# A change to a kernel

A Trainium2 kernel in raw Bass. Each change is traced through the code before it is run; then its result is given, and at the end why.

## The inputs

The reference program's inputs, by name, type and shape:

~~~text
x: float32 [32, 128, 128]
ctx_1024: float32 [32, 128, 128]
mask_BxS2_if1: int32 [32, 128]
L0_attn_W_in: float32 [128, 512]
L0_attn_conv_w: float32 [256, 1, 4]
L0_attn_conv_b: float32 [256]
L0_attn_W_x: float32 [256, 96]
L0_attn_W_dt: float32 [64, 256]
L0_attn_b_dt: float32 [256]
L0_attn_W_out: float32 [256, 128]
L0_attn_A_log: float32 [256, 16]
L0_attn_D: float32 [256]
L0_xattn_Wq: float32 [128, 128]
L0_xattn_Wk: float32 [128, 128]
L0_xattn_Wv: float32 [128, 128]
L0_xattn_Wo: float32 [128, 128]
L0_xattn_bo: float32 [128]
L0_ffn_gate_w: float32 [8, 128]
L0_ffn_w1: float32 [8, 512, 128]
L0_ffn_w2: float32 [8, 128, 512]
L0_ffn_w3: float32 [8, 512, 128]
~~~

## The kernel

This version passes the check below. Parts that the changes do not touch are left out, as marked.

~~~python
import concourse.bass as bass
from concourse import mybir
from contextlib import ExitStack
F32 = mybir.dt.float32
BF16 = mybir.dt.bfloat16
I32 = mybir.dt.int32
U32 = mybir.dt.uint32
ALU = mybir.AluOpType
ACT = mybir.ActivationFunctionType
AX = mybir.AxisListType
P = 128
B, L, D = 32, 128, 128
S = 4
G = B // S
T = S * L
DIN, NST, DTR, KCONV = 256, 16, 64, 4
H, HD = 16, 8
AHEAD = 3
E, F = 8, 512
FC = F // P
STRIDE = B * L + P
NT = (2 * B * L + E * (P - 1)) // P + 1
NT += -NT % 8
ROW = D + 2
EPS = 1e-5
NEG = -1e30
RESET = 1e25
ROUTER_LINKS, GAPS, CHOSEN = 24, 7, 11
def build(nc, a, out):
    ctx = ExitStack()
    with ctx:
        def sb(name, shape, dt=F32):
            return ctx.enter_context(nc.sbuf_tensor(name, shape, dt))
        def sem(name):
            return ctx.enter_context(nc.semaphore(name))
        ident = sb("ident", [P, P])
# ... lines 37 to 56 left out
        woT = sb("woT", [P, P])
# ... lines 58 to 90 left out
        sx = sb("sx", [P, S, D])
        stats = sb("stats", [P, S, 6])
        mv = sb("mv", [P, S, 2])
        lnv = sb("lnv", [P, S])
        rstd = sb("rstd", [P, S])
        x1 = sb("x1", [P, S, D])
        x1b = sb("x1b", [P, S, D])
# ... lines 98 to 117 left out
        aoT = sb("aoT", [P, T])
        x1T = aoT
        x2 = sb("x2", [P, S, ROW])
# ... lines 121 to 162 left out
        gT = delta[:, :, :].rearrange("p b (c n) -> p b c n", c=FC)
        ys = aoT[:, 0:4 * D].rearrange("p (b d) -> p b d", b=4)
        spare = sb("spare", [P, 8])
        place = sb("place", [P, 8])
        dest = sb("dest", [P, 8], I32)
        yk = [x[:, :, :].rearrange("p k (s d) -> p (k s) d", s=S) for x in (du, u, sres, zabs)]
        acc = (sx, pT[:, 0])
        fstats = pT[:, 1, 0, 0:2 * S * 6].rearrange("p (b s k) -> p b s k", b=2, k=6)
        fmv = pT[:, 1, 1, 0:2 * S * 2].rearrange("p (b s k) -> p b s k", b=2, k=2)
        frstd = pT[:, 1, 2, 0:2 * S].rearrange("p (b s) -> p b s", b=2)
        fin = (x1, x1b)
        bank = [ctx.enter_context(nc.psum_tensor(f"bank{i}", [P, 512], F32)) for i in (0, 1)]
        quad = ctx.enter_context(nc.psum_tensor("quad", [P, 4, 512], F32))
        bank += [quad[:, i] for i in range(4)]
        pair = ctx.enter_context(nc.psum_tensor("pair", [P, 2, 512], F32))
        bank += [pair[:, i] for i in range(2)]
        bank = [b if i > 1 else b[:, :] for i, b in enumerate(bank)]
        y_ps = quad[:, 2:4]
        xg = nc.dram_tensor("xg", (E * STRIDE + P, ROW), F32, kind="Internal").ap()
        y2 = nc.dram_tensor("y2", (2 * B * L + (NT + 1) * P, D), F32, kind="Internal").ap()
# ... lines 183 to 186 left out
        b_ps b_sb bu_sb a_ps h_sb c_ps hc_sb y_sum yg_sb o_ps
        ln_sum ln_stat ln_var ln_log ln_rstd x1_sb x1b_sb ln_part x1T_ps x1T_sb cT_ps cT_sb proj_ps v_ps v_sb rot_sb qk_sb k_heads_sb
        pad_sb mask_sb s_ps s_neg p_sb rden_sb v_zero rden_wide_sb pT_ps pT_sb pT3_sb pv_ps rdenT_ps rdenT_sb aoT_sb wo_ps
        x2_sb x2T_ps x2T_sb lg_ps route gexp_sb rank_ps pos_sb scat x2_sent
        tail tail_store table_sb table_link
        xs_load0 xs_load1 xs_load2 xs_load3 xsT_ps xsT_sb up_ps silu_sb gate_sb gT_ps gT_sb y_ps_s y_sb place_sb dest_sb y_out0 y_out1 y_out2 y_out3
# ... lines 193 to 199 left out
        W_LOADS, W_LATER = [], []
        def load(dst, src):
            W_LOADS.append((dst, src))
        def load_later(dst, src):
            W_LATER.append((dst, src))
# ... lines 205 to 214 left out
        load(d_col[:, :], a["D"])
        for dst, n in ((wqT, "WqT"), (wqrT, "WqrT"), (wkT, "WkT"), (wkrT, "WkrT"), (wvT, "WvT"), (woT, "WoT")):
            load_later(dst[:, :], a[n])
        load_later(bo_b[:, :], a["bo"].partition_broadcast(P))
        load_later(rope[:, :, :], a["rope"])
        load_later(gate_wT[:, :], a["gate_wT"])
        NW, NL = len(W_LOADS), len(W_LATER)
        def early(eng, which):
            for n in which.split():
                eng.sem_inc(s[n], 16 if n in ("fin_store0", "fin_store1") else 1)
        def plain(eng):
            eng.sem_inc(s["passed"], 1)
        @block.sync
        def _(sp):
            early(sp, "fin_store0 fin_store1")
            sp.dma_start(xn[:, :, :], xr[0]).then_inc(s["x_load"], 16)
            for dst, src in W_LOADS[::2]:
                sp.dma_start(dst, src).then_inc(s["w_load"], 16)
            for dst, src in W_LATER:
                sp.dma_start(dst, src).then_inc(s["w_later"], 16)
            def group_in(g, dst, src, count):
                sp.dma_start(dst[:, :, :], src[bass.ds(g, 1)].rearrange("g t s d -> (g t) s d")).then_inc(s[count], 16)
            def mask_in(g):
                sp.dma_start(mask_b[:, :], mr[bass.ds(g, 1)].rearrange("a t -> (a t)").partition_broadcast(P)).then_inc(s["mask_load"], 16)
            group_in(0, cn, cr, "ctx_load")
            mask_in(0)
            for dst, src in ((w1, a["w1T"]), (w3, a["w3T"])):
                sp.dma_start(dst[:, :, :], src).then_inc(s["w13_load"], 16)
            with sp.Fori(0, G - 1) as g:
                sp.wait_ge(s["cT_ps"], g + 1)
                plain(sp)
                group_in(g + 1, cn, cr, "ctx_load")
                sp.wait_ge(s["ln_sum"], 1 + g * 2 + 1)
                plain(sp)
                group_in(g + 1, xn, xr, "x_load")
                sp.wait_ge(s["pad_sb"], 1 + g + 1)
                plain(sp)
                mask_in(g + 1)
            sp.wait_ge(s["pv_ps"], G * S)
            sp.dma_start(w2, a["w2T"]).then_inc(s["w2_load"], 16)
            sp.wait_ge(s["tail"], 1)
            for e in range(E):
                r = sp.value_load(tail_i[0:1, e:e + 1], min_val=0, max_val=E * STRIDE - P)
                sp.dma_start(xg[bass.ds(r, P), :], zrow[:, :]).then_inc(s["tail_store"], 16)
            sp.dma_start(xg[E * STRIDE:, :], zrow[:, :]).then_inc(s["tail_store"], 16)
            sp.wait_ge(s["table_sb"], 1)
            sp.wait_ge(s["scat"], G * 2 * S * 16)
            sp.wait_ge(s["tail_store"], (E + 1) * 16)
            def rows_in(j, b):
                r = sp.value_load(table[0:1, 1, bass.ds(j, 1)], min_val=0, max_val=E * STRIDE)
                sp.dma_start(xs[:, b, :], xg[bass.ds(r, P), :]).then_inc(s[f"xs_load{b}"], 16)
            for j in range(4):
                rows_in(j, j)
            for j in range(3):
                sp.wait_ge(s["xsT_ps"], 1 + j + 1)
                sp.wait_ge(s["dest_sb"], j + 1)
                rows_in(j + 4, j)
            with sp.Fori(0, NT // 4) as it:
                for b in range(4):
                    j = it * 4 + b
                    sp.wait_ge(s["xsT_ps"], 1 + j + 4)
                    plain(sp)
                    sp.wait_ge(s["dest_sb"], j + 4)
                    plain(sp)
                    rows_in(j + 7, (b + 3) % 4)
            def results_in(g, b):
                sp.dma_start(yk[b].rearrange("p (s k) d -> p s (k d)", k=2), y2r[bass.ds(g, 1)].rearrange("g t s d -> (g t) s d")).then_inc(s[f"yk_load{b}"], 16)
            def store(g, b):
                for n in ("fin_sb", "fin_rest"):
                    sp.wait_ge(s[n], (g + 1) * (S // 2))
                    if not isinstance(g, int):
                        plain(sp)
                sp.dma_start(outr[bass.ds(g, 1)].rearrange("g t s d -> (g t) s d"), fin[b][:, :, :]).then_inc(s[f"fin_store{b}"], 16)
            for b in range(4):
# ... lines 289 to 300 left out
        def _(pool):
# ... lines 302 to 304 left out
            def link(ins):
                cs[0] += 1
                ins.then_inc(s["pool_const"], 1)
                pool.wait_ge(s["pool_const"], cs[0])
            link(g_.memset(ident[:, :], 0.0))
            link(g_.affine_select(out=ident[:, :], in_=ident[:, :], compare_op=ALU.not_equal, fill=1.0, base=0,
                                  pattern=[[-1, P]], channel_multiplier=1))
            link(g_.memset(causal[:, :], 0.0))
# ... lines 313 to 330 left out
            def work(g):
                pool.wait_ge(s["softp"], g + 1)
                pool.wait_ge(s["a_ps"], 1 + g * 2 * NST)
                g_.tensor_tensor(delta[:, :, :], zpos[:, :, :], zabs[:, :, :], ALU.add).then_inc(s["delta_sb"], 1)
                pool.wait_ge(s["delta_sb"], 1 + g + 1)
                g_.tensor_tensor(du[:, :, :], delta[:, :, :], u[:, :, :], ALU.mult).then_inc(s["du_sb"], 1)
                pool.wait_ge(s["du_sb"], g + 1)
                plain(pool)
                for h in range(2):
                    last = g_.memset(delta[:, h, :].rearrange("p (s t) -> p s t", s=S)[:, :, 0:1], RESET)
                    last.then_inc(s["delta_set"], 1)
                for n in range(NST):
                    pool.wait_ge(s["b_sb"], 1 + g * NST + n + 1)
                    pool.wait_ge(s["h_sb"], 1 + g * 2 * NST + max(0, 2 * n - 4))
                    g_.tensor_tensor(bu[:, n % 3], du[:, :, :], b_row[:, n % AHEAD, :].unsqueeze(1).broadcast_to((P, 2, T)),
                                     ALU.mult).then_inc(s["bu_sb"], 1)
                pool.wait_ge(s["hc_sb"], 1 + g * NST + NST)
                plain(pool)
                g_.memset(hst[:, 0:2], 0.0).then_inc(s["v_zero"], 1)
                pool.wait_ge(s["mask_load"], g * 16 + 16)
                plain(pool)
                g_.tensor_scalar(pad[:, :], mask_b[:, :], 0.0, NEG, ALU.is_equal, ALU.mult).then_inc(s["pad_sb"], 1)
                pool.wait_ge(s["pad_sb"], 1 + g + 1)
                pool.wait_ge(s["s_ps"], 1 + g * 16)
                g_.tensor_tensor(mbias[:, :, :], pad[:, :].rearrange("p (s t) -> p s t", s=S),
                                 causal[:, :].unsqueeze(1).broadcast_to((P, S, L)), ALU.add).then_inc(s["mask_sb"], 1)
                for i in (1, 0):
                    pool.wait_ge(s["rot_sb"], g * 4 + 4 - 2 * i)
                    g_.tensor_tensor(qk[:, i, :], rot[:, 2 * i, :], rot[:, 2 * i + 1, :], ALU.add).then_inc(s["qk_sb"], 1)
                pool.wait_ge(s["x1_sb"], g * S + S)
                pool.wait_ge(s["ln_sum"], 1 + g * 2)
                g_.tensor_tensor(x1b[:, :, :], x1[:, :, :], bo_b[:, :].unsqueeze(1).broadcast_to((P, S, D)), ALU.add).then_inc(s["x1b_sb"], 1)
            def scatter(g):
                pool.wait_ge(s["pos_sb"], 1 + g + 1)
                plain(pool)
                for t in range(S):
                    for k in range(2):
                        pool.indirect_dma_start(xg[:, :], bass.IndirectOffsetOnAxis(ap=pos[:, t, k:k + 1], axis=0),
                                                x2[:, t, :], None).then_inc(s["scat"], 16)
                pool.wait_ge(s["scat"], (g + 1) * 2 * S * 16)
                pool.sem_inc(s["x2_sent"], 1)
            pool.wait_ge(s["w_later"], 16 * NL)
            work(0)
            with pool.Fori(1, G) as g:
                work(g)
                scatter(g - 1)
            scatter(G - 1)
            with pool.Fori(0, NT // 8) as it:
                for b in range(8):
                    pool.wait_ge(s["y_sb"], 1 + it * 8 + b + 1)
                    plain(pool)
                    pool.indirect_dma_start(y2[:, :], bass.IndirectOffsetOnAxis(ap=dest[:, b:b + 1], axis=0),
                                            ys[:, b % 4, :], None).then_inc(s[f"y_out{b % 4}"], 16)
            with pool.Fori(0, G // 2) as it:
                for b in range(2):
                    pool.wait_ge(s["f_rstd"], 2 * it + b + 1)
                    plain(pool)
                    pool.wait_ge(s[f"fin_store{b}"], 16 + it * 16)
                    plain(pool)
                    for t in range(S // 2, S):
                        g_.tensor_scalar(fin[b][:, t, :], acc[b][:, t, :], fmv[:, b, t, 0:1], frstd[:, b, t:t + 1],
                                         ALU.subtract, ALU.mult).then_inc(s["fin_rest"], 1)
        @block.scalar
        def _(act):
            A = nc.scalar.activation
# ... lines 396 to 402 left out
            def x_in(m):
                act.wait_ge(s["xT_ps"], m + 1)
                A(xT[:, :, KCONV - 1:], bank[7].rearrange("p (s t) -> p s t", s=S), ACT.Copy).then_inc(s["xT_sb"], 1)
            def silus(m):
                nc.scalar.preload_act_table_set("silu_and_others")
                for h in range(2):
                    act.wait_ge(s["conv_ps"], m * 2 + h + 1)
                    A(u[:, h, :], bank[h], ACT.Silu, bias=conv_b[:, h:h + 1]).then_inc(s["u_sb"], 1)
                for h in range(2):
                    act.wait_ge(s["res_ps"], m * 2 + h + 1)
                    A(sres[:, h, :], bank[6 + h], ACT.Silu).then_inc(s["sres_sb"], 1)
                nc.scalar.preload_act_table_set("natural_log_exp_and_others")
            def bc_hi(m):
                act.wait_ge(s["bc_ps"], m + 1)
                A(bc3[:, :], bank[0][0:96, :], ACT.Copy).then_inc(s["bc_hi"], 1)
                act.wait_ge(s["dtl_ps"], m + 1)
                A(dtl[:, :], bank[1][0:DTR, :], ACT.Copy).then_inc(s["dtl_sb"], 1)
            def bc_middle(m):
                act.wait_ge(s["bc_res1"], m + 1)
                A(bc_mid[:, :], bc_rest[:, :], ACT.Copy).then_inc(s["bc_mid_s"], 1)
            def step_parts(m, h):
                act.wait_ge(s["delta_sb"], 1 + m)
                act.wait_ge(s["z_ps"], m * 2 + h + 1)
                A(zabs[:, h, :], bank[1], ACT.Abs, bias=b_dt[:, h:h + 1]).then_inc(s["zabs_sb"], 1)
                A(zpos[:, h, :], bank[1], ACT.Relu, bias=b_dt[:, h:h + 1]).then_inc(s["zabs_sb"], 1)
            def step_exp(m):
                act.wait_ge(s["zabs_sb"], m * 4 + 4)
                A(zabs[:, :, :], zabs[:, :, :], ACT.Exp, scale=-1.0).then_inc(s["zexp_sb"], 1)
            def step_log(m):
                act.wait_ge(s["zexp_sb"], m + 1)
                A(zabs[:, :, :], zabs[:, :, :], ACT.Ln, bias=one_col[:, :]).then_inc(s["softp"], 1)
            def b_out(m, n):
                act.wait_ge(s["b_ps"], m * NST + n + 1)
                act.wait_ge(s["bu_sb"], 1 + m * NST + max(0, n - AHEAD + 1))
                A(b_row[:, n % AHEAD, :], bank[n % 2], ACT.Copy).then_inc(s["b_sb"], 1)
            def decay(m, n):
                for h in range(2):
                    act.wait_ge(s["h_sb"], 1 + m * 2 * NST + max(0, 2 * n + h - 1))
                    A(bank[6 + h], delta[:, h, :], ACT.Exp, scale=a_neg[:, h, n:n + 1]).then_inc(s["a_ps"], 1)
            def scan_start(m):
                for n in range(AHEAD - 1):
                    b_out(m, n)
                act.wait_ge(s["delta_set"], m * 2 + 2)
                decay(m, 0)
            def group(g, last):
# ... lines 448 to 451 left out
                def ln_scale(k):
                    act.wait_ge(s["ln_var"], g * 2 + k + 1)
                    A(lnv[:, :], mv[:, :, 1], ACT.Ln, bias=eps_col[:, :]).then_inc(s["ln_log"], 1)
                    act.wait_ge(s["ln_log"], g * 2 + k + 1)
                    A(rstd[:, :], lnv[:, :], ACT.Exp, scale=-0.5).then_inc(s["ln_rstd"], 1)
                def exps(t, k):
                    if t >= 2:
                        act.wait_ge(s["pT_ps"], g * 16 + 4 * (t - 2) + 2 * k + 2)
                        act.wait_ge(s["rden_sb"], g * S + t - 1)
                    for h in range(8 * k, 8 * k + 8):
                        c, j = divmod(h, 4)
                        if j == 0:
                            act.wait_ge(s["s_neg"], g * 16 + 4 * t + c + 1)
                        last = A(prob[:, t % 2, c, j, :], bank[2 + c][:, j * L:(j + 1) * L], ACT.Exp, bias=nmax[:, t % 2, h:h + 1],
                                 accum_out=den[:, t % 2, h:h + 1])
                        if j == 3:
                            last.then_inc(s["p_sb"], 1)
                def pT_out(t, c):
                    act.wait_ge(s["pT_ps"], g * 16 + 4 * t + c + 1)
                    act.wait_ge(s["pv_ps"], g * S + t)
                    A(pT_half[c // 2][:, c % 2], bank[6 + c % 2].rearrange("p (j q) -> p j q", j=4), ACT.Copy).then_inc(s["pT_sb"], 1)
                def rdenT_out(t):
                    act.wait_ge(s["rdenT_ps"], g * S + t + 1)
                    A(rdenT[:, t % 2], bank[(t + 1) % 2][:, 2 * P:3 * P], ACT.Copy).then_inc(s["rdenT_sb"], 1)
# ... lines 476 to 526 left out
            with act.Fori(0, G - 1) as g:
                group(g, False)
            group(G - 1, True)
            def x_out(j, b):
                act.wait_ge(s["xsT_ps"], 1 + j + 1)
                A(xsT[:, b, :], bank[7][:, b * P:(b + 1) * P], ACT.Copy).then_inc(s["xsT_sb"], 1)
            def silu(j, b):
                act.wait_ge(s["up_ps"], 1 + 2 * j + 1)
                A(sl[:, b, :], bank[b], ACT.Silu).then_inc(s["silu_sb"], 1)
# ... lines 536 to 551 left out
                for b in range(2):
                    g = 2 * it + b
                    act.wait_ge(s["f_var"], g + 1)
                    A(lnv[:, :], fmv[:, b, :, 1], ACT.Ln, bias=eps_col[:, :]).then_inc(s["f_log"], 1)
                    act.wait_ge(s["f_log"], g + 1)
                    A(frstd[:, b, :], lnv[:, :], ACT.Exp, scale=-0.5).then_inc(s["f_rstd"], 1)
                    act.wait_ge(s["f_rstd"], g + 1)
        @block.vector
        def _(dve):
            v_ = nc.vector
            TT = v_.tensor_tensor
            early(dve, "ln_sum h_sb hc_sb acc_s route pos_sb gate_sb y_sb")
            dve.wait_ge(s["pool_const"], 19)
            v_.tensor_copy(identb[:, :], ident[:, :]).then_inc(s["dve_const"], 1)
            v_.tensor_reduce(out=hot[:, :], in_=ident[:, :].rearrange("p (h d) -> p h d", h=H), axis=AX.X, op=ALU.add).then_inc(s["dve_const"], 1)
            v_.tensor_reduce(out=sel32[:, :], in_=ident[0:96, 0:96].rearrange("p (r j) -> p j r", r=3), axis=AX.X, op=ALU.add).then_inc(s["dve_const"], 1)
            dve.wait_ge(s["dve_const"], 3)
            v_.tensor_reduce(out=own[:, :], in_=hot[:, :].rearrange("p (c j) -> p j c", c=4), axis=AX.X, op=ALU.add).then_inc(s["dve_const"], 1)
            v_.tensor_copy(sel[:, :, :], sel32[:, :].unsqueeze(2).broadcast_to((96, 2 * NST, P))).then_inc(s["dve_const"], 1)
            dve.wait_ge(s["w_load"], 16 * NW)
            TT(w_conv[:, :, :], conv_taps, w_in[:, 0:DIN].unsqueeze(1).broadcast_to((P, KCONV, DIN)), ALU.mult).then_inc(s["dve_const"], 1)
            for h in range(2):
                last = v_.tensor_scalar(d_diag[:, h, :], ident[:, :], d_col[:, h:h + 1], None, ALU.mult)
            last.then_inc(s["dve_const"], 1)
            dve.wait_ge(s["act_const"], 1)
            v_.tensor_scalar(a_neg[:, :, :], a_neg[:, :, :], -1.0, None, ALU.mult).then_inc(s["dve_const"], 1)
            dve.wait_ge(s["dve_const"], 8)
            def layer_norm(src, res, dst, g, k, added=range(S)):
                r = slice(added[0], S)
                TT(sx[:, r, :], src[:, r, :], res[:, r, :], ALU.add).then_inc(s["ln_sum"], 1)
                dve.wait_ge(s["ln_sum"], 1 + g * 2 + k + 1)
                for t in added:
                    end = v_.bn_stats(stats[:, t, :], sx[:, t, :])
                end.then_inc(s["ln_stat"], 1)
                dve.wait_ge(s["ln_stat"], g * 2 + k + 1)
                plain(dve)
                for t in range(S):
                    end = v_.bn_aggr(mv[:, t, :], stats[:, t, :])
                end.then_inc(s["ln_var"], 1)
                dve.wait_ge(s["ln_rstd"], g * 2 + k + 1)
                for t in range(S):
                    v_.tensor_scalar(dst[:, t, 0:D], sx[:, t, :], mv[:, t, 0:1], rstd[:, t:t + 1], ALU.subtract, ALU.mult).then_inc(s[("x1_sb", "x2_sb")[k]], 1)
            def bc_residue(m):
                dve.wait_ge(s["bc_hi"], m + 1)
                TT(bc_rest[:, :], bank[0][0:96, :], bc3[:, :], ALU.subtract).then_inc(s["bc_res1"], 1)
            def bc_low(m):
                dve.wait_ge(s["bc_mid_s"], m + 1)
                TT(bc3[64:96, :], bc_rest[64:96, :], bc_mid[64:96, :], ALU.subtract).then_inc(s["bc3_sb"], 1)
                v_.tensor_copy(bc3[32:64, :], bc_mid[32:64, :]).then_inc(s["bc3_sb"], 1)
            def states(m, n):
                dve.wait_ge(s["hc_sb"], 1 + m * NST + max(0, n - 2))
                for h in range(2):
                    dve.wait_ge(s["a_ps"], 1 + m * 2 * NST + 2 * n + h + 1)
                    dve.wait_ge(s["bu_sb"], 1 + m * NST + n + 1)
                    v_.tensor_tensor_scan(hst[:, n % 3, h, :], bank[6 + h], bu[:, n % 3, h, :], 0.0, ALU.mult, ALU.add).then_inc(s["h_sb"], 1)
            def group(g, last):
                def times_c(n):
                    dve.wait_ge(s["h_sb"], 1 + g * 2 * NST + 2 * n + 2)
                    dve.wait_ge(s["c_ps"], g * NST + n + 1)
                    dve.wait_ge(s["y_sum"], 1 + g * NST + max(0, n - 2))
                    TT(hc[:, n % 3], hst[:, n % 3], bank[2 + n % 2].unsqueeze(1).broadcast_to((P, 2, T)), ALU.mult).then_inc(s["hc_sb"], 1)
                for n in range(2, NST):
                    times_c(n - 2)
# ... lines 615 to 618 left out
                dve.wait_ge(s["sres_sb"], g * 2 + 2)
                TT(yg[:, :, :], y_ps, sres[:, :, :], ALU.mult).then_inc(s["yg_sb"], 1)
                dve.wait_ge(s["o_ps"], g + 1)
                layer_norm(bank[0].rearrange("p (s d) -> p s d", s=S), xn, x1, g, 0)
                for n, i in enumerate((2, 3, 0, 1)):
                    bk = 2 + i
                    dve.wait_ge(s["proj_ps"], g * 4 + n + 1)
                    TT(rot[:, i, :].rearrange("p (s t) -> p s t", s=S), bank[bk].rearrange("p (s t) -> p s t", s=S),
                       rope[:, i, :].unsqueeze(1).broadcast_to((P, S, L)), ALU.mult).then_inc(s["rot_sb"], 1)
                dve.wait_ge(s["qk_sb"], g * 2 + 2)
                for j in range(4):
                    v_.tensor_scalar(k_heads[:, j, :], qk[:, 1, :], own[:, j:j + 1], None, ALU.mult).then_inc(s["k_heads_sb"], 1)
                def maxima(t, k):
                    for c in (2 * k, 2 * k + 1):
                        dve.wait_ge(s["s_ps"], 1 + g * 16 + 4 * t + c + 1)
                        v_.tensor_reduce(out=nmax[:, t % 2, 4 * c:4 * c + 4], in_=bank[2 + c].rearrange("p (j m) -> p j m", j=4), axis=AX.X,
                                         op=ALU.max, negate=True).then_inc(s["s_neg"], 1)
                def inverses(t):
                    dve.wait_ge(s["p_sb"], g * 16 + 4 * t + 4)
                    v_.reciprocal(rden[:, t % 2, :], den[:, t % 2, :]).then_inc(s["rden_sb"], 1)
                    dve.wait_ge(s["rden_sb"], g * S + t + 1)
                    v_.tensor_copy(rden_wide[:, t % 2, :].rearrange("p (h d) -> p h d", h=H), rden[:, t % 2, :].unsqueeze(2).broadcast_to((P, H, HD))).then_inc(s["rden_wide_sb"], 1)
                def pT_out(t):
                    dve.wait_ge(s["pT_ps"], g * 16 + 4 * t + 4)
                    dve.wait_ge(s["pv_ps"], g * S + t)
                    v_.tensor_copy(pT_half[1][:, 1], bank[7].rearrange("p (j q) -> p j q", j=4)).then_inc(s["pT3_sb"], 1)
                def normed(t):
                    dve.wait_ge(s["pv_ps"], g * S + t + 1)
                    dve.wait_ge(s["rdenT_sb"], g * S + t + 1)
                    TT(aoT[:, t * L:(t + 1) * L], bank[t % 2][:, 0:L], rdenT[:, t % 2], ALU.mult).then_inc(s["aoT_sb"], 1)
                for k in range(2):
                    maxima(0, k)
                if not last:
                    bc_residue(g + 1)
                for t in range(S):
                    inverses(t)
                    if t + 1 < S:
                        maxima(t + 1, 0)
                    if t:
                        normed(t - 1)
                    if t + 1 < S:
                        maxima(t + 1, 1)
                    if t == 0 and not last:
                        bc_low(g + 1)
                    pT_out(t)
                dve.wait_ge(s["wo_ps"], g * 2 + 1)
                dve.wait_ge(s["x1b_sb"], g + 1)
                TT(sx[:, 0:S - 1, :], bank[2][:, 0:(S - 1) * D].rearrange("p (s d) -> p s d", d=D), x1b[:, 0:S - 1, :], ALU.add).then_inc(s["ln_part"], 1)
                dve.wait_ge(s["ln_part"], g + 1)
                plain(dve)
                for t in range(S - 1):
                    v_.bn_stats(stats[:, t, :], sx[:, t, :])
                normed(S - 1)
                dve.wait_ge(s["wo_ps"], g * 2 + 2)
                dve.wait_ge(s["x2_sent"], 1 + g)
                layer_norm(bank[3].rearrange("p (s d) -> p s d", s=S), x1b, x2, g, 1, range(S - 1, S))
                c = [0]
                def step(ins, wait=True):
                    c[0] += 1
                    ins.then_inc(s["route"], 1)
                    if wait:
                        dve.wait_ge(s["route"], 1 + g * ROUTER_LINKS + c[0])
                def both(x):
                    return x.unsqueeze(2).broadcast_to((P, S, 2, E))
                dve.wait_ge(s["x2_sb"], g * S + S)
                step(v_.tensor_copy(x2_all[:, bass.ds(g * S, S), :], x2[:, :, 0:D]), False)
                if not last:
                    states(g + 1, 0)
                dve.wait_ge(s["lg_ps"], g + 1)
                step(v_.tensor_copy(lg[:, :, :], bank[2][:, 0:S * E].rearrange("p (s e) -> p s e", s=S)))
                plain(dve)
                for t in range(S):
                    end = v_.max(m8[:, t, :], lg[:, t, :])
                step(end, False)
                step(v_.scalar_tensor_tensor(lab[:, :, :], lg[:, :, :], -1.0, lg[:, :, :], ALU.mult, ALU.max))
                plain(dve)
                for t in range(S):
                    end = v_.max_index(i8[:, t, :], m8[:, t, :], lg[:, t, :])
                step(end, False)
                mm = m8[:, :, 0:2].unsqueeze(3).broadcast_to((P, S, 2, E))
                step(TT(fac[:, :, :, :], both(lab[:, :, :]), mm, ALU.max), False)
                step(TT(gap[:, :, :, :], mm, both(lg[:, :, :]), ALU.subtract))
                assert c[0] == GAPS
                step(v_.tensor_copy(idxf[:, :, :], i8[:, :, 0:2]), False)
                step(v_.tensor_scalar(thr[:, :, :, :], fac[:, :, :, :], 0.02, None, ALU.mult))
                step(TT(oh[:, :, :, :], iota8[:, :].unsqueeze(1).unsqueeze(1).broadcast_to((P, S, 2, E)),
                        idxf[:, :, :].unsqueeze(3).broadcast_to((P, S, 2, E)), ALU.is_equal))
                step(TT(ohb[:, :, :], oh[:, :, 0, :], oh[:, :, 1, :], ALU.add), False)
                assert c[0] == CHOSEN
                step(TT(keep[:, :, :, :], thr[:, :, :, :], gap[:, :, :, :], ALU.is_ge))
                step(v_.tensor_copy(x2[:, :, D], tok2[:, :]), False)
                step(v_.tensor_copy(x2[:, :, D + 1], idxf[:, :, 1]), False)
                dve.wait_ge(s["rank_ps"], g + 1)
                rk = bank[2][:, 2 * S * E:(3 * S + 1) * E].rearrange("p (s e) -> p s e", e=E)
                step(TT(rank[:, :, :], rk[:, 0:S, :], base[:, :].unsqueeze(1).broadcast_to((P, S, E)), ALU.add))
                step(TT(base[:, :], base[:, :], rk[:, S, :], ALU.add), False)
                step(TT(prk[:, :, :, :], both(rank[:, :, :]), oh[:, :, :, :], ALU.mult))
                step(v_.tensor_reduce(out=posf[:, :, :], in_=prk[:, :, :, :], axis=AX.X, op=ALU.add))
                v_.tensor_copy(pos[:, :, :], posf[:, :, :]).then_inc(s["pos_sb"], 1)
                if not last:
                    states(g + 1, 1)
                step(v_.tensor_scalar(tok2[:, :], tok2[:, :], float(2 * S * L), None, ALU.add), False)
                step(TT(keep[:, :, 1, :], keep[:, :, 1, :], oh[:, :, 0, :], ALU.is_gt), False)
                dve.wait_ge(s["gexp_sb"], g + 1)
                step(v_.tensor_scalar(gexp[:, :, :, :], gexp[:, :, :, :], 1.0, None, ALU.min))
                step(TT(gexp[:, :, :, :], gexp[:, :, :, :], keep[:, :, :, :], ALU.mult))
                step(v_.tensor_reduce(out=gsum[:, :, :], in_=gexp[:, :, :, :], axis=AX.X, op=ALU.add))
                step(v_.reciprocal(gates_all[:, bass.ds(g * S, S), :], gsum[:, :, :]))
                assert c[0] == ROUTER_LINKS
# ... lines 728 to 732 left out
            with dve.Fori(0, G - 1) as g:
                group(g, False)
            group(G - 1, True)
            v_.tensor_copy(tail_i[:, :], base[:, :]).then_inc(s["tail"], 1)
            k = [0]
            def tlink(ins):
                k[0] += 1
                ins.then_inc(s["table_link"], 1)
                dve.wait_ge(s["table_link"], k[0])
            N2 = NT + 8
            tlink(TT(cnt[:, :], base[:, :], erow[:, :], ALU.subtract))
            tlink(TT(full[:, :, :], cnt[:, :].unsqueeze(2).broadcast_to((P, E, B)), k128[:, :].unsqueeze(1).broadcast_to((P, E, B)), ALU.is_gt))
            tlink(v_.tensor_reduce(out=ntile[:, :], in_=full[:, :, :], axis=AX.X, op=ALU.add))
            tlink(v_.tensor_tensor_scan(cum[:, :], ones8[:, :], ntile[:, :], 0.0, ALU.mult, ALU.add))
            tlink(TT(ind[:, :, :], jrow[:, :].unsqueeze(2).broadcast_to((P, N2, E)), cum[:, :].unsqueeze(1).broadcast_to((P, N2, E)), ALU.is_ge))
            tlink(v_.tensor_reduce(out=t_e[:, :], in_=ind[:, :, :], axis=AX.X, op=ALU.add))
            tlink(v_.tensor_scalar(jump[:, :], ntile[:, :], float(-P), float(STRIDE), ALU.mult, ALU.add))
            tlink(TT(wsum[:, :, :], ind[:, :, :], jump[:, :].unsqueeze(1).broadcast_to((P, N2, E)), ALU.mult))
            tlink(v_.tensor_reduce(out=t_row[:, :], in_=wsum[:, :, :], axis=AX.X, op=ALU.add))
            tlink(v_.tensor_scalar(j128[:, :], jrow[:, :], float(P), None, ALU.mult))
            tlink(TT(t_row[:, :], t_row[:, :], j128[:, :], ALU.add))
            tlink(v_.tensor_scalar(t_row[:, :], t_row[:, :], float(E * STRIDE), None, ALU.min))
            tlink(v_.tensor_scalar(t_e[:, :], t_e[:, :], float(E - 1), None, ALU.min))
            tlink(v_.tensor_copy(table[:, 0, :], t_e[:, :]))
            v_.tensor_copy(table[:, 1, :], t_row[:, :]).then_inc(s["table_sb"], 1)
            def gate(j, b):
                dve.wait_ge(s["up_ps"], 1 + 2 * j + 2)
                dve.wait_ge(s["silu_sb"], j + 1)
                TT(gg[:, b, :], sl[:, b, :], bank[2 + b], ALU.mult).then_inc(s["gate_sb"], 1)
            def destinations(j, load, turn, slot):
                dve.wait_ge(s[f"xs_load{load}"], turn * 16 + 16)
                second = xs[:, load, D + 1:D + 2]
                v_.tensor_scalar(spare[:, slot:slot + 1], second, 0.0, j128[:, bass.ds(j, 1)], ALU.is_lt, ALU.mult)
                v_.scalar_tensor_tensor(place[:, slot:slot + 1], second, t_e[:, bass.ds(j, 1)], xs[:, load, D:D + 1],
                                        ALU.is_equal, ALU.add).then_inc(s["place_sb"], 1)
                dve.wait_ge(s["place_sb"], j + 1)
                TT(dest[:, slot:slot + 1], spare[:, slot:slot + 1], place[:, slot:slot + 1], ALU.add).then_inc(s["dest_sb"], 1)
            def eight_tiles(it):
                for b in range(8):
                    j = it * 8 + b
                    gate(j + 2, b % 2)
                    dve.wait_ge(s["y_ps_s"], j + 1)
                    if not (isinstance(it, int) and b < 4):
                        dve.wait_ge(s[f"y_out{b % 4}"], (2 * it + b // 4) * 16)
                    v_.tensor_copy(ys[:, b % 4, :], bank[6][:, b % 2 * P:(b % 2 + 1) * P]).then_inc(s["y_sb"], 1)
                    destinations(j + 3, (b + 3) % 4, 2 * it + (b + 3) // 4, (b + 3) % 8)
# ... lines 779 to 785 left out
            def combine(g, load, turn):
# ... lines 787 to 791 left out
                for k in range(2):
                    for t in range(S):
                        src = x2_all[:, bass.ds(g * S + t, 1), :].rearrange("p a d -> p (a d)") if k == 0 else acc[b][:, t, :]
                        v_.scalar_tensor_tensor(acc[b][:, t, :], yk[load][:, 2 * t + k, :],
                                                gates_all[:, bass.ds(g * S + t, 1), k], src, ALU.mult, ALU.add).then_inc(s["acc_s"], 1)
                    dve.wait_ge(s["acc_s"], 1 + g * 2 * S + (k + 1) * S)
                for t in range(S):
                    end = v_.bn_stats(fstats[:, b, t, :], acc[b][:, t, :])
                end.then_inc(s["f_stat"], 1)
                dve.wait_ge(s["f_stat"], g + 1)
                plain(dve)
                for t in range(S):
                    end = v_.bn_aggr(fmv[:, b, t, :], fstats[:, b, t, :])
                end.then_inc(s["f_var"], 1)
            def last_norm(g, b, turn):
                dve.wait_ge(s["f_rstd"], g + 1)
                dve.wait_ge(s[f"fin_store{b}"], 16 + turn * 16)
                for t in range(S // 2):
                    v_.tensor_scalar(fin[b][:, t, :], acc[b][:, t, :], fmv[:, b, t, 0:1], frstd[:, b, t:t + 1],
                                     ALU.subtract, ALU.mult).then_inc(s["fin_sb"], 1)
            def four_groups(it, first=False):
                for b in range(4):
                    combine(4 * it + b, b, it)
                    if not (first and b == 0):
                        last_norm(4 * it + b - 1, (b + 1) % 2, 2 * it + (b - 1) // 2)
# ... lines 817 to 821 left out
        def _(pe):
            MM = nc.tensor.matmul
            TR = nc.tensor.transpose
# ... lines 825 to 827 left out
            def x_t(m):
                pe.wait_ge(s["x_load"], m * 16 + 16)
                for t in range(S):
                    last = TR(bank[7][:, t * L:(t + 1) * L], xn[:, t, :], ident[:, :])
                last.then_inc(s["xT_ps"], 1)
            def conv(m):
                pe.wait_ge(s["xT_sb"], m + 1)
                for h in range(2):
                    for k in range(KCONV):
                        last = MM(bank[h].rearrange("p (s t) -> p s t", s=S), w_conv[:, k, h * P:(h + 1) * P], xT[:, :, k:k + L],
                                  start=(k == 0), stop=(k == KCONV - 1))
                    last.then_inc(s["conv_ps"], 1)
            def res(m):
                for h in range(2):
                    MM(bank[6 + h].rearrange("p (s t) -> p s t", s=S), w_in[:, DIN + h * P:DIN + (h + 1) * P], xT[:, :, KCONV - 1:],
                       start=True, stop=True).then_inc(s["res_ps"], 1)
            def bc_dtl(m):
                pe.wait_ge(s["u_sb"], m * 2 + 2)
                for h in range(2):
                    last = MM(bank[0][0:96, :], w_bc[:, h].rearrange("p r n -> p (r n)"), u[:, h, :], start=(h == 0), stop=(h == 1))
                last.then_inc(s["bc_ps"], 1)
                for h in range(2):
                    last = MM(bank[1][0:DTR, :], w_dtl[:, h, :], u[:, h, :], start=(h == 0), stop=(h == 1))
                last.then_inc(s["dtl_ps"], 1)
            def steps(m, h):
                pe.wait_ge(s["dtl_sb"], m + 1)
                if h:
                    pe.wait_ge(s["zabs_sb"], m * 4 + 2)
                MM(bank[1], w_dt[:, h * P:(h + 1) * P], dtl[:, :], start=True, stop=True).then_inc(s["z_ps"], 1)
            def row_b(m, n):
                pe.wait_ge(s["b_sb"], 1 + m * NST + max(0, n - 1))
                MM(bank[n % 2], sel[:, n, :], bc3[:, :], start=True, stop=True).then_inc(s["b_ps"], 1)
            def scan_start(m):
                pe.wait_ge(s["bc3_sb"], m * 2 + 2)
                row_b(m, 0)
                row_b(m, 1)
                for h in range(2):
                    MM(bank[4 + h], d_diag[:, h, :], u[:, h, :], start=True, stop=False, skip_group_check=True)
            def group(g, final):
                def row_c(n):
                    pe.wait_ge(s["hc_sb"], 1 + g * NST + max(0, n - 1))
                    MM(bank[2 + n % 2], sel[:, NST + n, :], bc3[:, :], start=True, stop=True).then_inc(s["c_ps"], 1)
                pe.wait_ge(s["pos_sb"], 1 + g)
                row_c(0)
                row_c(1)
                for n in range(NST):
# ... lines 874 to 878 left out
                    for h in range(2):
                        last = MM(bank[4 + h], ident[:, :], hc[:, n % 3, h, :], start=False, stop=(n == NST - 1), skip_group_check=True)
                    last.then_inc(s["y_sum"], 1)
                pe.wait_ge(s["yg_sb"], g + 1)
                for t in range(S):
                    for h in range(2):
                        last = MM(bank[0][:, t * D:(t + 1) * D], yg[:, h, t * L:(t + 1) * L], w_out[:, h, :], start=(h == 0), stop=(h == 1))
                last.then_inc(s["o_ps"], 1)
                pe.wait_ge(s["ctx_load"], g * 16 + 16)
                for t in range(S):
                    last = TR(bank[1][:, t * L:(t + 1) * L], cn[:, t, :], ident[:, :])
                last.then_inc(s["cT_ps"], 1)
                pe.wait_ge(s["cT_sb"], g + 1)
                MM(bank[4], wkT[:, :], cT[:, :], start=True, stop=True).then_inc(s["proj_ps"], 1)
                MM(bank[5], wkrT[:, :], cT[:, :], start=True, stop=True).then_inc(s["proj_ps"], 1)
                for t in range(S):
                    last = MM(bank[6][:, t * D:(t + 1) * D], cT[:, t * L:(t + 1) * L], wvT[:, :], start=True, stop=True)
                last.then_inc(s["v_ps"], 1)
                pe.wait_ge(s["x1_sb"], g * S + S)
                for t in range(S):
                    last = TR(bank[0][:, t * L:(t + 1) * L], x1[:, t, :], ident[:, :])
                last.then_inc(s["x1T_ps"], 1)
                if not final:
                    x_t(g + 1)
                pe.wait_ge(s["x1T_sb"], g + 1)
                MM(bank[2], wqT[:, :], x1T[:, :], start=True, stop=True).then_inc(s["proj_ps"], 1)
                MM(bank[3], wqrT[:, :], x1T[:, :], start=True, stop=True).then_inc(s["proj_ps"], 1)
                if not final:
                    conv(g + 1)
# ... lines 908 to 911 left out
                def scores(t, k):
                    for c in (2 * k, 2 * k + 1):
                        if t:
                            pe.wait_ge(s["p_sb"], g * 16 + 4 * (t - 1) + c + 1)
                        o = bank[2 + c].rearrange("p (j m) -> p j m", j=4)
                        MM(o, identb[:, :], mbias[:, t, :].unsqueeze(1).broadcast_to((P, 4, L)), start=True, stop=False)
                    for c in (2 * k, 2 * k + 1):
                        o = bank[2 + c].rearrange("p (j m) -> p j m", j=4)
                        r = slice(32 * c, 32 * c + 32)
                        MM(o, qk[r, 0, t * L:(t + 1) * L], k_heads[r, :, t * L:(t + 1) * L], start=False, stop=True).then_inc(s["s_ps"], 1)
                def head_t(t, c):
                    pe.wait_ge(s["p_sb"], g * 16 + 4 * t + c + 1)
                    if c == 1 and t:
                        pe.wait_ge(s["pT3_sb"], g * S + t)
                    elif c != 1 and (c or t):
                        pe.wait_ge(s["pT_sb"], g * 12 + 3 * t + (0, 0, 1, 2)[c])
                    for j in range(4):
                        last = TR(bank[6 + c % 2][:, j * L:(j + 1) * L], prob[:, t % 2, c, j, :], ident[:, :])
                    last.then_inc(s["pT_ps"], 1)
                def inverses_t(t):
                    pe.wait_ge(s["rden_wide_sb"], g * S + t + 1)
                    if t:
                        pe.wait_ge(s["aoT_sb"], g * S + t)
                    TR(bank[(t + 1) % 2][:, 2 * P:3 * P], rden_wide[:, t % 2, :], ident[:, :]).then_inc(s["rdenT_ps"], 1)
                def heads_v(t):
                    pe.wait_ge(s["pT_sb"], g * 12 + 3 * t + 3)
                    pe.wait_ge(s["pT3_sb"], g * S + t + 1)
                    if t >= 2:
                        pe.wait_ge(s["aoT_sb"], g * S + t - 1)
                    for j in range(4):
                        for c in range(4):
                            last = MM(bank[t % 2][32 * c:32 * c + 32, 0:L], v_block[:, t, 4 * c + j, :], pT_half[c // 2][:, c % 2, j, :],
                                      start=(j == 0), stop=(j == 3), skip_group_check=True)
                    last.then_inc(s["pv_ps"], 1)
                def out_proj(ts, b):
                    pe.wait_ge(s["aoT_sb"], g * S + ts[-1] + 1)
                    for t in ts:
                        last = MM(bank[b][:, t * D:(t + 1) * D], aoT[:, t * L:(t + 1) * L], woT[:, :], start=True, stop=True)
                    last.then_inc(s["wo_ps"], 1)
                pe.wait_ge(s["k_heads_sb"], g * 4 + 4)
                scores(0, 0)
                scores(0, 1)
                if not final:
                    bc_dtl(g + 1)
                    pe.wait_ge(s["sres_sb"], g * 2 + 4)
                pe.wait_ge(s["v_sb"], g + 1)
                for t in range(S):
                    if t + 1 < S:
                        scores(t + 1, 0)
                    if t == 1 and not final:
                        pe.wait_ge(s["bc_res1"], g + 2)
                        pe.wait_ge(s["zabs_sb"], g * 4 + 8)
                    if t:
                        inverses_t(t - 1)
                        heads_v(t - 1)
                    head_t(t, 0)
                    head_t(t, 1)
                    if t == 0 and not final:
                        steps(g + 1, 0)
                    if t + 1 < S:
                        scores(t + 1, 1)
                    if t == 0 and not final:
                        steps(g + 1, 1)
                    head_t(t, 2)
                    head_t(t, 3)
                    if t == S - 1:
                        out_proj(range(S - 1), 2)
                inverses_t(S - 1)
                heads_v(S - 1)
                out_proj((S - 1,), 3)
                if not final:
                    scan_start(g + 1)
                pe.wait_ge(s["x2_sb"], g * S + S)
                for t in range(S):
                    last = TR(bank[3][:, t * L:(t + 1) * L], x2[:, t, 0:D], ident[:, :])
                last.then_inc(s["x2T_ps"], 1)
                pe.wait_ge(s["x2T_sb"], g + 1)
                for t in range(S):
                    last = MM(bank[2][:, t * E:(t + 1) * E], x2T[:, t * L:(t + 1) * L], gate_wT[:, :], start=True, stop=True)
                last.then_inc(s["lg_ps"], 1)
                if not final:
# ... lines 993 to 995 left out
                for t in range(S + 1):
                    o = bank[2][:, (2 * S + t) * E:(2 * S + t + 1) * E]
                    for r in range(t):
                        last = MM(o, ones_b[:, :], ohb[:, r, :], start=(r == 0), stop=(t == S and r == S - 1))
                    if t < S:
                        last = MM(o, tri[:, :], ohb[:, t, :], start=(t == 0), stop=True)
                last.then_inc(s["rank_ps"], 1)
            x_t(0)
# ... lines 1004 to 1014 left out
            with pe.Fori(0, G - 1) as g:
                group(g, False)
            group(G - 1, True)
            def rows_t(j, b, turn, load):
                pe.wait_ge(s[f"xs_load{load}"], turn * 16 + 16)
                pe.wait_ge(s["xsT_sb"], j)
                TR(bank[7][:, b * P:(b + 1) * P], xs[:, load, 0:D], ident[:, :]).then_inc(s["xsT_ps"], 1)
            def up(j, b):
                e = pe.value_load(table[0:1, 0, bass.ds(j, 1)], min_val=0, max_val=E - 1)
                pe.wait_ge(s["xsT_sb"], j + 1)
                MM(bank[b], xsT[:, b, :], w1[:, bass.ds(e, 1), :].rearrange("p a f -> p (a f)"), start=True, stop=True).then_inc(s["up_ps"], 1)
                MM(bank[2 + b], xsT[:, b, :], w3[:, bass.ds(e, 1), :].rearrange("p a f -> p (a f)"), start=True, stop=True).then_inc(s["up_ps"], 1)
            def gated_t(j, b):
                pe.wait_ge(s["gate_sb"], 1 + j + 1)
                for c in range(FC):
                    last = TR(bank[4 + b][:, c * P:(c + 1) * P], gg[:, b, c * P:(c + 1) * P], ident[:, :])
                last.then_inc(s["gT_ps"], 1)
            def down(j, b):
                e = pe.value_load(table[0:1, 0, bass.ds(j, 1)], min_val=0, max_val=E - 1)
                pe.wait_ge(s["gT_sb"], j + 1)
                pe.wait_ge(s["y_sb"], 1 + j)
                for c in range(FC):
                    last = MM(bank[6][:, b * P:(b + 1) * P], gT[:, b, c, :], w2[:, bass.ds(e, 1), c, :].rearrange("p a d -> p (a d)"),
                              start=(c == 0), stop=(c == FC - 1))
                last.then_inc(s["y_ps_s"], 1)
# ... lines 1040 to 1055 left out
def kernel(**inputs):
# ... lines 1057 to 1062 left out
    def halves(w):
        return c(np.moveaxis(w.reshape((2, 128) + w.shape[1:]), 0, 1))
# ... lines 1065 to 1067 left out
    cos = np.repeat(np.tile(np.cos(ang).T, (H, 1)), 2, axis=0)
    sin = np.repeat(np.tile(np.sin(ang).T, (H, 1)), 2, axis=0)
# ... lines 1070 to 1084 left out
    aps = {k: nc.dram_tensor(f"in_{k}", v.shape, mb.dt.from_np(v.dtype), kind="ExternalInput").ap() for k, v in arrays.items()}
    o = nc.dram_tensor("out_0", (B, L, D), mb.dt.float32, kind="ExternalOutput").ap()
# ... lines 1087 to 1090 left out
~~~

## The check

Each version is built for the chip and then run in the instruction-level simulator with its race detector on. The run must end, and the outputs must be finite and agree with the reference within bounds. A version can fail by a data race, a semaphore race, a deadlock, NaN or inf, wrong values, a read of memory that it has not written, or a refusal by the build. The simulator fills memory that was never written with NaN and refuses most reads of bytes that still belong to an earlier tile.

## Change 1, to the kernel above

~~~diff
--- before.py
+++ after.py
@@ -244,7 +244,7 @@
                 sp.wait_ge(s["cT_ps"], g + 1)
                 plain(sp)
                 group_in(g + 1, cn, cr, "ctx_load")
-                sp.wait_ge(s["ln_sum"], 1 + g * 2 + 1)
+                sp.wait_ge(s["ln_sum"], 1 + g + 1)
                 plain(sp)
                 group_in(g + 1, xn, xr, "x_load")
                 sp.wait_ge(s["pad_sb"], 1 + g + 1)
@@ -358,7 +358,7 @@
                     pool.wait_ge(s["rot_sb"], g * 4 + 4 - 2 * i)
                     g_.tensor_tensor(qk[:, i, :], rot[:, 2 * i, :], rot[:, 2 * i + 1, :], ALU.add).then_inc(s["qk_sb"], 1)
                 pool.wait_ge(s["x1_sb"], g * S + S)
-                pool.wait_ge(s["ln_sum"], 1 + g * 2)
+                pool.wait_ge(s["ln_sum"], 1 + g)
                 g_.tensor_tensor(x1b[:, :, :], x1[:, :, :], bo_b[:, :].unsqueeze(1).broadcast_to((P, S, D)), ALU.add).then_inc(s["x1b_sb"], 1)
             def scatter(g):
                 pool.wait_ge(s["pos_sb"], 1 + g + 1)
@@ -579,7 +579,7 @@
             def layer_norm(src, res, dst, g, k, added=range(S)):
                 r = slice(added[0], S)
                 TT(sx[:, r, :], src[:, r, :], res[:, r, :], ALU.add).then_inc(s["ln_sum"], 1)
-                dve.wait_ge(s["ln_sum"], 1 + g * 2 + k + 1)
+                dve.wait_ge(s["ln_sum"], 1 + g + 1)
                 for t in added:
                     end = v_.bn_stats(stats[:, t, :], sx[:, t, :])
                 end.then_inc(s["ln_stat"], 1)
@@ -662,16 +662,21 @@
                         bc_low(g + 1)
                     pT_out(t)
                 dve.wait_ge(s["wo_ps"], g * 2 + 1)
-                dve.wait_ge(s["x1b_sb"], g + 1)
-                TT(sx[:, 0:S - 1, :], bank[2][:, 0:(S - 1) * D].rearrange("p (s d) -> p s d", d=D), x1b[:, 0:S - 1, :], ALU.add).then_inc(s["ln_part"], 1)
-                dve.wait_ge(s["ln_part"], g + 1)
-                plain(dve)
                 for t in range(S - 1):
-                    v_.bn_stats(stats[:, t, :], sx[:, t, :])
+                    v_.bn_stats(stats[:, t, :], bank[2][:, t * D:(t + 1) * D])
                 normed(S - 1)
                 dve.wait_ge(s["wo_ps"], g * 2 + 2)
+                v_.bn_stats(stats[:, S - 1, :], bank[3][:, (S - 1) * D:S * D]).then_inc(s["ln_stat"], 1)
+                dve.wait_ge(s["ln_stat"], g * 2 + 2)
+                plain(dve)
+                for t in range(S):
+                    end = v_.bn_aggr(mv[:, t, :], stats[:, t, :])
+                end.then_inc(s["ln_var"], 1)
                 dve.wait_ge(s["x2_sent"], 1 + g)
-                layer_norm(bank[3].rearrange("p (s d) -> p s d", s=S), x1b, x2, g, 1, range(S - 1, S))
+                dve.wait_ge(s["ln_rstd"], g * 2 + 2)
+                for t in range(S):
+                    v_.tensor_scalar(x2[:, t, 0:D], bank[3 if t == S - 1 else 2][:, t * D:(t + 1) * D], mv[:, t, 0:1], rstd[:, t:t + 1],
+                                     ALU.subtract, ALU.mult).then_inc(s["x2_sb"], 1)
                 c = [0]
                 def step(ins, wait=True):
                     c[0] += 1
@@ -944,9 +949,11 @@
                                       start=(j == 0), stop=(j == 3), skip_group_check=True)
                     last.then_inc(s["pv_ps"], 1)
                 def out_proj(ts, b):
+                    pe.wait_ge(s["x1b_sb"], g + 1)
+                    MM(bank[b][:, ts[0] * D:(ts[-1] + 1) * D], ident[:, :], x1b[:, ts[0]:ts[-1] + 1, :], start=True, stop=False, skip_group_check=True)
                     pe.wait_ge(s["aoT_sb"], g * S + ts[-1] + 1)
                     for t in ts:
-                        last = MM(bank[b][:, t * D:(t + 1) * D], aoT[:, t * L:(t + 1) * L], woT[:, :], start=True, stop=True)
+                        last = MM(bank[b][:, t * D:(t + 1) * D], aoT[:, t * L:(t + 1) * L], woT[:, :], start=False, stop=True, skip_group_check=True)
                     last.then_inc(s["wo_ps"], 1)
                 pe.wait_ge(s["k_heads_sb"], g * 4 + 4)
                 scores(0, 0)
~~~

### Trace

1. The hunks, in order.
 - sp: the `ln_sum` wait that guards the `xn` reload goes from `1 + g * 2 + 1` to `1 + g + 1`.
 - pool: the `ln_sum` wait before `x1b` is written goes from `1 + g * 2` to `1 + g`.
 - `layer_norm`: its own `ln_sum` wait goes to `1 + g + 1`.
 - DVE `group`: the second sum into `sx`, the `x1b_sb` wait and the `ln_part` wait go. `bn_stats` reads `bank[2]` and `bank[3]`. `ln_stat`, `ln_var` and `ln_rstd` are handled inline. `x2` is formed from PSUM.
 - PE `out_proj`: an `x1b_sb` wait and an identity matmul of `x1b` with `start=True` are added, and the `woT` matmuls become `start=False`.

2. Count of `ln_sum`. `early(dve, "ln_sum ...")` gives 1. The only printed increment left is in `layer_norm`, called once per group with k=0. The values after the sums are 2, 3, ..., 9 for g=0..7. The DVE wait `1 + g + 1` is 2 at g=0, 5 at g=3 and 9 at g=7, each met by its own sum. The sp wait is 2 at g=0 and 8 at g=6, the sum of the same group. Before the change that wait also named the k=0 sum, so the `xn` reload follows the same event. The counts agree.

3. Pool's wait is `1 + g`: 1 at g=0, 2 at g=1, 8 at g=7. It used to show that the second sum of g-1 had finished reading `x1b`. The reader is now PE: `MM(bank[b]..., ident[:, :], x1b[:, ts[0]:ts[-1] + 1, :], ...)`. Can Pool overwrite `x1b` while PE reads it? Pool also executes `pool.wait_ge(s["x1_sb"], g * S + S)`. DVE makes those increments in group g, after `dve.wait_ge(s["wo_ps"], g * 2 + 2)` of group g-1. That count is on PE's last `out_proj` matmul, and the Trainium skill on TensorE says matmuls start and complete in program order. So both identity matmuls of g-1 precede Pool's write of g. For g=1 the chain is wo_ps=2, x1_sb=8, then the write. The `x1_sb` wait closes it.

4. Removed waits. `x1b_sb` on DVE had also protected `x1` against the next group's write while Pool reads it. PE now waits `x1b_sb >= g + 1` before the matmuls that raise `wo_ps`, and DVE waits `wo_ps`, so the edge survives through PE. `sx` is read by the x1 `tensor_scalar` lines and next written by the sum of g+1. The path x1_sb, Pool, x1b_sb, PE, wo_ps, DVE lies between them. `ln_part` ordered `sx` before `bn_stats`; the new `bn_stats` does not read `sx`.

5. Deadlock through the new PE wait? Pool's `x1b` needs `x1_sb`, `bo_b`, the already reached `ln_sum`, and the earlier Pool work: delta, du, bu, the memsets, pad, mask and two `qk` adds. `s_ps` at `1 + g * 16` concerns the previous group's scores, and `rot_sb` needs projections issued well before `out_proj`. PE has already passed `k_heads_sb`, which needs `qk_sb`. Nothing Pool waits on before `x1b` comes from `out_proj(g)`. At g=0 `x1b_sb` reaches 1 and PE wants 1; at g=7 both are 8. The second call waits on the same value. No cycle.

6. Is bank 2 free when the identity matmul starts, now ahead of the `aoT_sb` wait? The previous content is scores for t=3, c=0. `head_t(3, 0)` has waited `p_sb >= g*16 + 13`, counted on the last exp that reads bank 2; that exp follows `s_neg`, so the DVE maximum is over too. Bank 3 (c=1) is freed by `head_t(3, 1)` with `p_sb >= g*16 + 14`. `out_proj(range(S - 1), 2)` comes after both, and the bank 3 call later still. Free.

7. Accumulation. In bank 2 the start matmul covers columns 0:384, N=384, below 512. It clears the bank's bits, writes `x1b` and sets the bits on 0:384. The three `start=False` matmuls at 0:128, 128:256 and 256:384 then add. In bank 3, ts=(3,) covers 384:512, started and added likewise. No second start falls in either bank before the reads. By the Trainium skill on PSUM a seed other than 0 goes through the PE with the first-matmul flag, which is the form here, or is added after evacuation. `ident`, `x1b` and `woT` are all F32, the identity is symmetric, and the scan already sums `hc` through `ident`. Values: x1b plus the projection, equal to the old sum apart from rounding.

8. Operand shapes. The output is `[128, 384]` while the moving operand is `[128, 3, 128]`; element counts and order agree, and likewise `[128, 128]` against `[128, 1, 128]`. Other printed matmuls give both sides equal rank. Would the builder object? No printed line settles that, and the Trainium skill does not say; the encoded patterns are legal. A small doubt stays.

9. DVE reads of PSUM. `bn_stats` takes one fp32 PSUM input of 128 elements and writes SBUF, which VectorE may do. The `tensor_scalar` for `x2` reads one PSUM tensor; `mv` and `rstd` are pointer scalars in SBUF. t=0..2 use bank 2 at `t*D`, t=3 uses bank 3 at 384:512, matching `out_proj`. The bank 2 reads follow `wo_ps >= 2g+1`, the bank 3 reads `2g+2`.

10. Do banks 2 and 3 stay untouched until `x2` is formed? After `out_proj` in bank 3 PE runs `scan_start(g+1)` on banks 0, 1, 4 and 5, then `pe.wait_ge(s["x2_sb"], g * S + S)`, which counts all four reads, and only then transposes into bank 3; `lg` into bank 2 comes after that. While DVE reads bank 2, PE fills bank 0/1 and then bank 3, other banks. Printed ACT work there uses banks 0, 1, 6 and 7. Some ACT lines are left out and not guessed. No collision in the printed code.

11. Statistics. `ln_stat` is raised at k=0 to 2g+1 and by the t=3 `bn_stats` to 2g+2; the wait is `g * 2 + 2`. The three earlier `bn_stats` are ahead on the same FIFO queue. `stats` was last read by the k=0 `bn_aggr`, finished before `ln_rstd >= 2g+1`. `ln_var` reaches 2g+2, which `ln_scale(1)` waits for as `g * 2 + k + 1`; `ln_rstd` then reaches 2g+2. `mv` and `rstd` are complete before the `x2` lines. For g=0 all go 1, 2; for g=7 they go 15, 16. These balance.

12. `x2` is still written after `x2_sent >= 1 + g`, so the scatter DMAs of g-1 have landed. `x2_sb` gets four increments per group, as PE and DVE expect. The next group's `bn_aggr` into `mv` follows `dve.wait_ge(s["x2_sb"], ...)`. `ROUTER_LINKS` is unaffected. The final phase reuses `sx`, `x1` and `x1b`; PE's last read of `x1b` is ordered through `wo_ps` = 16. `combine` is partly left out.

13. Weighing: no fault was found. The riskiest new access is PE's read of `x1b` against Pool's next write, closed by Pool's `x1_sb` wait behind DVE's `wo_ps` wait. Second is the direct PSUM reading, closed by PE's `x2_sb` wait. The leftover doubt is the unequal rank of the matmul operands and the unseen lines. The forecast is that it passes.

Verdict before the run: it passes the check (chance of passing: 83 in 100).

### Result

The version passed the check. It also gave the right result on a Trainium2 chip.

## Why change 1 passed

A near version deadlocked:

~~~text
DeadlockException: Deadlock detected!
simulate(): machine quiescent with 17 timeline(s) still parked — deadlock:
  Core 0: DVE waits for an instruction of its own.
  The program has branches, so an instruction said to be still to come may never run.
  Core 0: DVE is stuck at I-2079 (EventSemaphore, just before kernel.py:589): ln_stat (Sem142) is 2 and must be >= 3. DVE I-2075 (BNStats, kernel.py:584) adds 1 on each pass of its loop, and DVE is stuck in that loop at I-2079; 1 more instruction would add to it.
~~~

From that version to this one:

~~~diff
--- before.py
+++ after.py
@@ -245,5 +245,5 @@
                 plain(sp)
                 group_in(g + 1, cn, cr, "ctx_load")
-                sp.wait_ge(s["ln_sum"], 1 + g * 2 + 1)
+                sp.wait_ge(s["ln_sum"], 1 + g + 1)
                 plain(sp)
                 group_in(g + 1, xn, xr, "x_load")
@@ -359,5 +359,5 @@
                     g_.tensor_tensor(qk[:, i, :], rot[:, 2 * i, :], rot[:, 2 * i + 1, :], ALU.add).then_inc(s["qk_sb"], 1)
                 pool.wait_ge(s["x1_sb"], g * S + S)
-                pool.wait_ge(s["ln_sum"], 1 + g * 2)
+                pool.wait_ge(s["ln_sum"], 1 + g)
                 g_.tensor_tensor(x1b[:, :, :], x1[:, :, :], bo_b[:, :].unsqueeze(1).broadcast_to((P, S, D)), ALU.add).then_inc(s["x1b_sb"], 1)
             def scatter(g):
@@ -580,5 +580,5 @@
                 r = slice(added[0], S)
                 TT(sx[:, r, :], src[:, r, :], res[:, r, :], ALU.add).then_inc(s["ln_sum"], 1)
-                dve.wait_ge(s["ln_sum"], 1 + g * 2 + k + 1)
+                dve.wait_ge(s["ln_sum"], 1 + g + 1)
                 for t in added:
                     end = v_.bn_stats(stats[:, t, :], sx[:, t, :])
@@ -667,6 +667,6 @@
                 normed(S - 1)
                 dve.wait_ge(s["wo_ps"], g * 2 + 2)
-                v_.bn_stats(stats[:, S - 1, :], bank[3][:, (S - 1) * D:S * D]).then_inc(s["ln_sum"], 1)
-                dve.wait_ge(s["ln_sum"], 1 + g * 2 + 2)
+                v_.bn_stats(stats[:, S - 1, :], bank[3][:, (S - 1) * D:S * D]).then_inc(s["ln_stat"], 1)
+                dve.wait_ge(s["ln_stat"], g * 2 + 2)
                 plain(dve)
                 for t in range(S):
~~~

Each group must still raise `ln_stat` twice, because `layer_norm` waits on `s["ln_stat"], g * 2 + k + 1`, although it now runs only with k=0. The second increment comes from the t=3 `bn_stats` with `.then_inc(s["ln_stat"], 1)`, followed by a wait for `g * 2 + 2`. Counts are 1, 2 in group 0 and 3, 4 in group 1.

The near version put that increment on `ln_sum`. `ln_stat` was then 1 after group 0 and 2 after group 1's first statistics, while the wait at g=1, k=0 asks for 3. That is the message: `ln_stat` "is 2 and must be >= 3", DVE waiting for an instruction of its own. Its `ln_sum` did rise twice per group, so its old waits matched. Moving the increment leaves one `ln_sum` per group, and the three waits `1 + g + 1`, `1 + g` and `1 + g + 1` follow that. The rule is counting from the code.

The data side holds too. The `x1b` seed enters through an identity matmul with `start=True`, and `start=False` matmuls add to it, a form the Trainium skill on PSUM gives. Pool's next write of `x1b` waits on `x1_sb`, which DVE raises only after `wo_ps`. PE reuses banks 2 and 3 only after `x2_sb`.

The trace in hindsight. The forecast was right. Step 11 decided it, with the `ln_stat` counts 2g+1 and 2g+2, and step 2 with `ln_sum` at 2 to 9; those are the counts on which the near version differs. Steps 3, 7 and 10 close the `x1b` reuse, the accumulation and the bank reuse.



The result settles step 8's doubt: the build accepts the 2-D output against the 3-D `x1b` operand. Step 10 left ACT lines open. Step 12 rests on left-out lines for the early `x2_sent` increment and for the reuse of `sx`, `x1` and `x1b` in the final phase. The simulator run found no fault there, and the chip run gave the right result.

To carry over. When a change drops one of two increments per loop pass or moves it to another semaphore, recount both semaphores at the first and second pass against every wait on them, including the waits inside a shared helper such as `layer_norm`.
